# A change to a kernel

A Trainium2 kernel in Tile. Each change is traced through the code before it is run; then its result is given, and at the end why.

## The inputs

From the reference program:

~~~python
kernel_name = 'mk_adj_ffn_d2_adj_256_032f1b'
~~~

The reference program's inputs, by name, type and shape:

~~~text
x: float32 [128, 64, 256]
adj: int32 [128, 64, 64]
L0_gnn_W: float32 [256, 256]
L0_gnn_a: float32 [512, 1]
L0_ffn_router_w: float32 [8, 256]
L0_ffn_w1: float32 [8, 256, 256]
L0_ffn_b1: float32 [8, 256]
L0_ffn_w2: float32 [8, 256, 256]
L0_ffn_b2: float32 [8, 256]
L1_gnn_W: float32 [256, 256]
L1_gnn_a: float32 [512, 1]
L1_ffn_Wg: float32 [256, 8]
L1_ffn_bg: float32 [8]
L1_ffn_bias: float32 [8]
L1_ffn_W1: float32 [8, 256, 512]
L1_ffn_b1: float32 [8, 512]
L1_ffn_W2: float32 [8, 512, 256]
L1_ffn_b2: float32 [8, 256]
~~~

## The kernel

This version passes the check below.

~~~python
from contextlib import ExitStack
import concourse.bass as bass
import concourse.tile as tile
from concourse import mybir
from concourse.masks import make_identity, make_upper_triangular
from concourse._compat import with_exitstack
F32 = mybir.dt.float32
I32 = mybir.dt.int32
AF = mybir.ActivationFunctionType
ALU = mybir.AluOpType
AX = mybir.AxisListType
SP = mybir.EngineType.SP
ORDERED = {SP, mybir.EngineType.PE, mybir.EngineType.DVE, mybir.EngineType.Activation}
P = 128
NG = 64
D = 256
KD = D // P
E = 8
TT = 4
TB = TT * P
NEG_BIG = 9000000000000000.0
LN_EPS = 1e-5
ALPHA = 0.2
SL = 256
ST = SL // P
ROW = [D + 2, D + 4]
META = D
@with_exitstack
def adj_ffn_kernel(
    ctx: ExitStack,
    tc: tile.TileContext,
    x: bass.AP,
    adj: bass.AP,
    gnn_w: list,
    gnn_a: list,
    router: list,
    w1: list,
    b1: list,
    w2: list,
    b2: list,
    bg: bass.AP,
    gbias: bass.AP,
    out: bass.AP,
):
    nc = tc.nc
    N = x.shape[0]
    NT = N // P
    NB = N // TB
    CUT = NB // 2 + 1
    CAP = N + 2 * SL
    SB = 2 * TB // SL
    FIRST = 3
    LAG = 2
    SR = SB * LAG
    SF = SR + E - 1
    KS = (2 * LAG + 2) * SB // 2
    HC = [w.shape[2] // P for w in w1]
    O2 = [KD * h * P for h in HC]
    OB2 = [o + h * D for o, h in zip(O2, HC)]
    OB1 = [o + D for o in OB2]
    WC = [o + h for o, h in zip(OB1, HC)]
    const = ctx.enter_context(tc.tile_pool(name="const", bufs=1))
    work = ctx.enter_context(tc.tile_pool(name="work", bufs=3))
    small = ctx.enter_context(tc.tile_pool(name="small", bufs=2))
    slot = ctx.enter_context(tc.tile_pool(name="slot", bufs=2))
    ps_c = ctx.enter_context(tc.tile_pool(name="ps_c", bufs=2, space=bass.MemoryType.PSUM))
    ps_s = ctx.enter_context(tc.tile_pool(name="ps_s", bufs=1, space=bass.MemoryType.PSUM))
    x_t = x.rearrange("(b t p) d -> b p t d", t=TT, p=P)
    adj_t = adj.rearrange("(b t p) j -> b p t j", t=TT, p=P)
    out_t = out.rearrange("(b t p) d -> b p t d", t=TT, p=P)
    def dram(name, shape):
        return nc.dram_tensor(name, shape, F32, kind="Internal").ap()
    lists = [dram(f"lists{l}", (E * CAP + E * SL, ROW[l])) for l in range(2)]
    bcat = [dram(f"bcat{l}", (E, P, D + HC[l])) for l in range(2)]
    mid = dram("mid", (N, D))
    res = [dram(f"res{i}", (2 * N, D)) for i in range(2)]
    mid_t = mid.rearrange("(b t p) d -> b p t d", t=TT, p=P)
    res_t = [r.rearrange("(b t p k) d -> b p t (k d)", t=TT, p=P, k=2) for r in res]
    sums_t = [mid_t, out_t]
    def part(b):
        return int(b >= CUT)
    ctx.enter_context(tc.manual_schedule(engines=ORDERED))
    ident = const.tile([P, P], F32, name="ident")
    make_identity(nc, ident)
    imod = const.tile([P, NG], F32, name="imod")
    nc.gpsimd.tensor_tensor(imod, ident[:, 0:NG], ident[:, NG : 2 * NG], ALU.add)
    same = const.tile([P, P], F32, name="same")
    nc.gpsimd.memset(same, 0.0)
    for g in range(2):
        r = slice(g * NG, (g + 1) * NG)
        nc.gpsimd.memset(same[r, r], 1.0)
    nhalf = const.tile([P, TT], F32, name="nhalf")
    nc.gpsimd.memset(nhalf, -0.5)
    before = const.tile([P, P], F32, name="before")
    make_upper_triangular(nc, before, 1.0, diag=False)
    ones = const.tile([P, P], F32, name="ones")
    nc.gpsimd.memset(ones, 1.0)
    order = const.tile([P, E], F32, name="order")
    eidx = const.tile([P, 2 * E + 1], F32, name="eidx")
    start = const.tile([P, E], F32, name="start")
    upto = const.tile([P, E, E], F32, name="upto")
    nc.gpsimd.memset(upto, 0.0)
    for e in range(E):
        nc.gpsimd.memset(order[:, e : e + 1], float(E - e))
        nc.gpsimd.memset(start[:, e : e + 1], float(e * CAP))
        nc.gpsimd.memset(upto[:, e, 0 : e + 1], 1.0)
    for e in range(2 * E + 1):
        nc.gpsimd.memset(eidx[:, e : e + 1], float(e))
    pad = const.tile([P, ST, ROW[1]], F32, name="pad")
    nc.gpsimd.memset(pad, 0.0)
    nc.gpsimd.memset(pad[:, :, META : META + 1], float(2 * N))
    nc.gpsimd.memset(pad[:, :, META + 1 : META + 2], -1.0)
    pT_bd = [const.tile([P, TT, P], F32, name=f"pT_bd{i}") for i in range(3)]
    for t in pT_bd:
        nc.gpsimd.memset(t, 0.0)
    gw, av = [], []
    def load_gw(l):
        gw.append(const.tile([P, KD, D + 2], F32, name=f"gw{l}"))
        av.append(const.tile([P, KD, 2], F32, name=f"av{l}"))
        nc.sync.dma_start(
            out=gw[l][:, :, 0:D], in_=gnn_w[l].rearrange("(k p) f -> p k f", p=P)
        )
        nc.sync.dma_start(out=av[l], in_=gnn_a[l])
    def make_gw(l):
        wt = work.tile([P, KD, D], F32, tag="xt", name=f"wt{l}", bufs=2)
        for o in range(KD):
            pt = ps_c.tile([P, D], F32, tag="a", name=f"pwt{l}_{o}")
            for k in range(KD):
                nc.tensor.transpose(
                    pt[:, k * P : (k + 1) * P], gw[l][:, k, o * P : (o + 1) * P], ident
                )
            nc.scalar.copy(wt[:, o, :], pt)
        for k in range(KD):
            pa = ps_c.tile([P, 2], F32, tag="a", name=f"pa{l}_{k}")
            for o in range(KD):
                nc.tensor.matmul(
                    pa,
                    lhsT=wt[:, o, k * P : (k + 1) * P],
                    rhs=av[l][:, o, :],
                    start=(o == 0),
                    stop=(o == KD - 1),
                )
            nc.scalar.copy(gw[l][:, k, D : D + 2], pa)
    rw = [const.tile([P, KD, E], F32, name=f"rw{l}") for l in range(2)]
    gb2 = const.tile([P, 2, E], F32, name="gb2")
    def load_router():
        for l in range(2):
            nc.sync.dma_start(out=rw[l], in_=router[l].rearrange("(k p) e -> p k e", p=P))
        nc.sync.dma_start(out=gb2[:, 0, :], in_=bg.partition_broadcast(P))
        nc.sync.dma_start(out=gb2[:, 1, :], in_=gbias.partition_broadcast(P))
    def counted(name, shape, pattern, base, mult):
        ti = work.tile(shape, I32, tag="ee", name=f"{name}_i")
        nc.gpsimd.iota(ti, pattern=pattern, base=base, channel_multiplier=mult)
        t = const.tile(shape, F32, name=name)
        nc.vector.tensor_copy(t, ti)
        return t
    def gather_biases(l):
        tb = work.tile([P, E, D + HC[l]], F32, tag="yb", name=f"tb{l}", bufs=2)
        nc.sync.dma_start(
            out=tb[:, :, 0:D],
            in_=b2[l].rearrange("e d -> (e d)").partition_broadcast(P).rearrange(
                "p (e d) -> p e d", e=E
            ),
        )
        nc.sync.dma_start(out=tb[:, :, D : D + HC[l]], in_=b1[l])
        if l == 0:
            nc.vector.tensor_scalar(tb[:, :, 0:D], tb[:, :, 0:D], -2.0, None, ALU.add)
        return tb
    def put_biases(l, tb):
        nc.sync.dma_start(out=bcat[l].rearrange("e p d -> p e d"), in_=tb)
    def ln_stats(xb, name):
        st = small.tile([P, TT, 6], F32, tag="st", name=f"st_{name}")
        mv = small.tile([P, TT, 2], F32, tag="mv", name=f"mv_{name}", bufs=4)
        for t in range(TT):
            nc.vector.bn_stats(st[:, t, :], xb[:, t, :])
            nc.vector.bn_aggr(mv[:, t, :], st[:, t, :])
        ve = small.tile([P, TT], F32, tag="ve", name=f"ve_{name}")
        nc.vector.tensor_scalar(ve, mv[:, :, 1], LN_EPS, None, ALU.add)
        rs = small.tile([P, TT], F32, tag="rs", name=f"rs_{name}", bufs=4)
        nc.gpsimd.tensor_tensor(rs, ve, nhalf, ALU.pow)
        return mv, rs
    def ln_apply(xb, stats, outs, name):
        mv, rs = stats
        nb = small.tile([P, TT], F32, tag="nb", name=f"nb_{name}", bufs=4)
        nc.vector.scalar_tensor_tensor(nb, mv[:, :, 0], -1.0, rs, ALU.mult, ALU.mult)
        for t in range(TT):
            nc.scalar.activation(
                outs(t), xb[:, t, :], AF.Identity, bias=nb[:, t : t + 1], scale=rs[:, t : t + 1]
            )
        return nb
    def transposed(src, tag, ptag, name, both):
        xt = work.tile([P, KD, TB], F32, tag=tag, name=f"xt_{name}", bufs=2)
        for k in range(KD):
            pt = ps_c.tile([P, TB], F32, tag=ptag, name=f"pt_{name}_{k}")
            for t in range(TT):
                nc.tensor.transpose(
                    pt[:, t * P : (t + 1) * P], src[:, t, k * P : (k + 1) * P], ident
                )
            if k % 2 == 0 and not both:
                nc.vector.tensor_copy(xt[:, k, :], pt)
            else:
                nc.scalar.copy(xt[:, k, :], pt)
        return xt
    def attend(l, b, blk):
        name = f"g{l}_{b}"
        xs, yb, ai = blk["in"]
        for i in range(2):
            for t in range(TT * l * i // 2, TT * l * (i + 1) // 2):
                for k in range(2):
                    nc.vector.scalar_tensor_tensor(
                        xs[:, t, :],
                        yb[:, t, k * D : (k + 1) * D],
                        cs[:, b * TT + t, k : k + 1],
                        xs[:, t, :],
                        ALU.mult,
                        ALU.add,
                    )
            yield
        stats = ln_stats(xs, name)
        m = work.tile([P, TT, NG], F32, tag="cap", name=f"cap_{name}")
        nc.gpsimd.tensor_scalar(m, ai, 0.0, -NEG_BIG, ALU.is_le, ALU.mult)
        yield
        xn = work.tile([P, TT, D], F32, tag="xn", name=f"xn_{name}", bufs=2)
        ln_apply(xs, stats, lambda t: xn[:, t, :], name)
        yield
        xt = transposed(xn, "xt", "a", name, l == 0 and b < FIRST)
        yield
        wh = work.tile([P, TT, D + 2], F32, tag="wh", name=f"wh_{name}")
        for t in range(TT):
            pw = ps_c.tile([P, D + 2], F32, tag="a", name=f"pw_{name}_{t}")
            for k in range(KD):
                nc.tensor.matmul(
                    pw,
                    lhsT=xt[:, k, t * P : (t + 1) * P],
                    rhs=gw[l][:, k, :],
                    start=(k == 0),
                    stop=(k == KD - 1),
                )
            nc.scalar.copy(wh[:, t, :], pw)
        yield
        sm2 = work.tile([P, TT, NG], F32, tag="sm2", name=f"sm2_{name}")
        nc.vector.tensor_tensor(
            sm2,
            imod.unsqueeze(1).to_broadcast([P, TT, NG]),
            wh[:, :, D + 1 : D + 2].to_broadcast([P, TT, NG]),
            ALU.mult,
        )
        yield
        pe = ps_c.tile([P, TT, NG], F32, tag="a", name=f"pe_{name}")
        nc.tensor.matmul(pe, lhsT=same, rhs=sm2, start=True, stop=False)
        nc.tensor.matmul(
            pe,
            lhsT=ident,
            rhs=wh[:, :, D : D + 1].to_broadcast([P, TT, NG]),
            start=False,
            stop=True,
        )
        ee = work.tile([P, TT, NG], F32, tag="ee", name=f"ee_{name}")
        if l == 1:
            nc.scalar.copy(ee, pe)
            nc.vector.scalar_tensor_tensor(ee, ee, ALPHA, ee, ALU.mult, ALU.max)
            nc.vector.tensor_tensor(ee, ee, m, ALU.add)
        else:
            nc.vector.tensor_tensor(ee, pe, m, ALU.add)
        mx = small.tile([P, TT], F32, tag="emx", name=f"emx_{name}")
        nc.vector.tensor_reduce(mx, ee, AX.X, ALU.max, negate=True)
        sm = small.tile([P, TT], F32, tag="esm", name=f"esm_{name}")
        for t in range(TT):
            nc.scalar.activation(
                ee[:, t, :], ee[:, t, :], AF.Exp, bias=mx[:, t : t + 1],
                accum_out=sm[:, t : t + 1],
            )
        yield
        rc = small.tile([P, TT], F32, tag="erc", name=f"erc_{name}")
        nc.vector.reciprocal(rc, sm)
        nc.vector.tensor_tensor(ee, ee, rc.unsqueeze(2).to_broadcast([P, TT, NG]), ALU.mult)
        yield
        pp = ps_c.tile([NG, TT, P], F32, tag="a", name=f"pp_{name}")
        for t in range(TT):
            nc.tensor.transpose(pp[:, t, :], ee[:, t, :], ident)
        pT = pT_bd[(NB * l + b) % 3]
        nc.vector.tensor_copy(pT[0:NG, :, 0:NG], pp[:, :, 0:NG])
        nc.scalar.copy(pT[NG:P, :, NG:P], pp[:, :, NG:P])
        yield
        po, ex = [], []
        for h in range(TT // 2):
            po.append(ps_c.tile([P, 2, D], F32, tag="a", name=f"po_{name}_{h}"))
            for j in range(2):
                nc.tensor.matmul(
                    po[h][:, j, :],
                    lhsT=pT[:, 2 * h + j, :],
                    rhs=wh[:, 2 * h + j, 0:D],
                    start=True,
                    stop=True,
                )
            ex.append(work.tile([P, 2, D], F32, tag="ex", name=f"ex_{name}_{h}"))
            nc.scalar.activation(ex[h], po[h], AF.Exp)
        yield
        xb = work.tile([P, TT, D], F32, tag="xb", name=f"xb_{name}")
        blk["xb"] = xb
        rs = [slice(2 * h, 2 * h + 2) for h in range(TT // 2)]
        for h, r in enumerate(rs):
            nc.vector.scalar_tensor_tensor(xb[:, r, :], po[h], 0.0, xs[:, r, :], ALU.max, ALU.add)
        yield
        for h, r in enumerate(rs):
            nc.vector.scalar_tensor_tensor(
                xb[:, r, :], ex[h], 1.0, xb[:, r, :], ALU.min, ALU.add
            )
    def largest(lg, name):
        mx = small.tile([P, TT], F32, tag="mx", name=f"mx_{name}", bufs=4)
        nc.vector.tensor_reduce(mx, lg, AX.X, ALU.max)
        eq = small.tile([P, TT, E], F32, tag="eq", name=f"eq_{name}")
        nc.vector.tensor_tensor(
            eq, lg, mx.unsqueeze(2).to_broadcast([P, TT, E]), ALU.is_equal
        )
        nc.vector.tensor_tensor(
            eq, eq, order.unsqueeze(1).to_broadcast([P, TT, E]), ALU.mult
        )
        mo = small.tile([P, TT], F32, tag="mo", name=f"mo_{name}", bufs=4)
        nc.vector.tensor_reduce(mo, eq, AX.X, ALU.max)
        oh = small.tile([P, TT, E], F32, tag="oh", name=f"oh_{name}", bufs=4)
        nc.vector.tensor_tensor(
            oh, eq, mo.unsqueeze(2).to_broadcast([P, TT, E]), ALU.is_equal
        )
        return mx, mo, oh
    cs = const.tile([P, NT, 2], F32, name="cs")
    base = [start, start]
    done = [None, None]
    written = [[], []]
    filled = [[], []]
    summed = []
    def unordered(group, ins, keep=()):
        tc.declare_no_dep(
            ins.ins, group=group, keep=[i.ins for i in keep], reason="different rows"
        )
        tc.add_to_no_dep_group(group, ins.ins)
    def route(l, b, blk):
        name = f"r{l}_{b}"
        xb = blk["xb"]
        stats = ln_stats(xb, name)
        yield
        tn = work.tile([P, TT, ROW[1]], F32, tag="tn", name=f"tn_{name}")
        nb = ln_apply(xb, stats, lambda t: tn[:, t, 0:D], name)
        if l == 0:
            rs1 = small.tile([P, TT], F32, tag="rs1", name=f"rs1_{name}")
            nc.vector.tensor_scalar(rs1, stats[1], 1.0, None, ALU.add)
        yield
        tT = transposed(tn, "tT", "r", name, l == 0 and b < FIRST)
        yield
        pl = ps_c.tile([P, TT, E], F32, tag="r", name=f"pl_{name}")
        for t in range(TT):
            for k in range(KD):
                nc.tensor.matmul(
                    pl[:, t, :],
                    lhsT=tT[:, k, t * P : (t + 1) * P],
                    rhs=rw[l][:, k, :],
                    start=(k == 0),
                    stop=(k == KD - 1),
                )
        lg = small.tile([P, TT, E], F32, tag="lg", name=f"lg_{name}")
        if l == 0:
            nc.vector.tensor_copy(lg, pl)
        else:
            nc.vector.tensor_tensor(lg, pl, gb2[:, 0:1, :].to_broadcast([P, TT, E]), ALU.add)
            nc.vector.tensor_tensor(lg, lg, gb2[:, 1:2, :].to_broadcast([P, TT, E]), ALU.add)
        m1, o1, oh1 = largest(lg, f"{name}a")
        if l == 0:
            for t in range(TT):
                nc.scalar.activation(
                    xb[:, t, :], xb[:, t, :], AF.Identity, bias=nb[:, t : t + 1],
                    scale=rs1[:, t : t + 1],
                )
        ins = nc.gpsimd.dma_start(out=sums_t[l][b], in_=xb)
        if l == 1:
            unordered("sums", ins)
            summed.append(ins)
        yield
        l2 = small.tile([P, TT, E], F32, tag="l2", name=f"l2_{name}")
        nc.vector.scalar_tensor_tensor(l2, oh1, -1e30, lg, ALU.mult, ALU.add)
        m2, o2, oh2 = largest(l2, f"{name}b")
        mm = small.tile([P, TT, E], F32, tag="mm", name=f"mm_{name}")
        nc.vector.tensor_tensor(mm, oh1, oh2, ALU.add)
        q = small.tile([P, TT], F32, tag="q", name=f"q_{name}")
        nc.vector.tensor_tensor(q, m2, m1, ALU.subtract)
        yield
        nc.scalar.activation(q, q, AF.Exp)
        yield
        r = slice(b * TT, (b + 1) * TT)
        c1 = small.tile([P, TT], F32, tag="c1", name=f"c1_{name}")
        nc.vector.tensor_scalar(c1, q, 1.0, None, ALU.add)
        nc.vector.tensor_scalar(
            tn[:, :, META + 1 : META + 2], o1.unsqueeze(2), -1.0, float(E), ALU.mult, ALU.add
        )
        if l == 0:
            nc.vector.tensor_copy(tn[:, :, META : META + 1], token2[:, r].unsqueeze(2))
            w1st, w2nd, less = cs[:, r, 0:1], cs[:, r, 1:2], 0.0
        else:
            nc.vector.tensor_copy(tn[:, :, META : META + 1], token[:, r].unsqueeze(2))
            w1st, w2nd, less = tn[:, :, META + 2 : META + 3], tn[:, :, META + 3 : META + 4], 1.0
        nc.vector.reciprocal(w1st, c1.unsqueeze(2))
        nc.vector.scalar_tensor_tensor(
            w2nd, q.unsqueeze(2), less, w1st, ALU.subtract, ALU.mult
        )
        yield
        pn = ps_c.tile([P, 2, TT * E], F32, tag="r", name=f"pn_{name}")
        mf = mm.rearrange("p t e -> p (t e)")
        nc.tensor.matmul(pn[:, 0, :], lhsT=before, rhs=mf, start=True, stop=True)
        nc.tensor.matmul(pn[:, 1, :], lhsT=ones, rhs=mf, start=True, stop=True)
        at = small.tile([P, TT + 1, E], F32, tag="at", name=f"at_{name}", bufs=3)
        nc.vector.tensor_copy(at[:, 0, :], base[l])
        for t in range(TT):
            nc.vector.tensor_tensor(
                at[:, t + 1, :], at[:, t, :], pn[:, 1, t * E : (t + 1) * E], ALU.add
            )
        base[l] = at[:, TT, :]
        ps = small.tile([P, TT, E], F32, tag="ps", name=f"ps_{name}")
        nc.vector.tensor_tensor(
            ps, pn[:, 0, :].rearrange("p (t e) -> p t e", e=E), at[:, 0:TT, :], ALU.add
        )
        pos = small.tile([P, 2, TT], F32, tag="pos", name=f"pos_{name}")
        for k, oh in enumerate((oh1, oh2)):
            nc.vector.tensor_tensor(oh, oh, ps, ALU.mult)
            nc.vector.tensor_reduce(pos[:, k, :], oh, AX.X, ALU.add)
        ix = small.tile([P, 2, TT], I32, tag="ix", name=f"ix_{name}")
        nc.vector.tensor_copy(ix, pos)
        yield
        wr = []
        for t in range(TT):
            for k in range(2):
                ins = nc.gpsimd.indirect_dma_start(
                    out=lists[l],
                    out_offset=bass.IndirectOffsetOnAxis(ap=ix[:, k, t : t + 1], axis=0),
                    in_=tn[:, t, 0 : ROW[l]],
                    in_offset=None,
                )
                unordered(f"lists{l}", ins, keep=filled[l])
                wr.append(ins)
        written[l].append(wr)
        yield
        if b - (CUT if b >= CUT and l == 0 else 0) >= LAG:
            slots.take(l, b, SB, plan(l, f"p{l}_{b}", SB))
        if b == NB - 1 or (l == 0 and b == CUT - 1):
            bi = small.tile([P, E], I32, tag="bi", name=f"bi{l}_{b}")
            nc.vector.tensor_copy(bi, base[l])
            yield
            for e in range(0, E, 2):
                fill_up(l, bi, range(e, e + 2))
                yield
            slots.take(l, b, SF, rests(l, f"p{l}_{b}r"), True)
    def fill_up(l, bi, es):
        wr = []
        for e in es:
            r = nc.values_load(
                bi[0:1, e : e + 1], engines=[SP], min_val=0, max_val=E * CAP - SL,
                skip_runtime_bounds_check_because="a list ends within its room",
            )
            ins = nc.sync.dma_start(
                out=lists[l][bass.ds(r, SL), :].rearrange("(t p) d -> p t d", p=P),
                in_=pad[:, :, 0 : ROW[l]],
            )
            unordered(f"lists{l}", ins)
            wr.append(ins)
        written[l].append(wr)
        filled[l].extend(wr)
    def waiting(lf, name):
        gt = small.tile([P, E, KS], F32, tag="gt", name=f"gt_{name}")
        nc.vector.tensor_tensor(
            gt,
            lf.unsqueeze(2).to_broadcast([P, E, KS]),
            steps.unsqueeze(1).to_broadcast([P, E, KS]),
            ALU.is_gt,
        )
        ns = small.tile([P, E], F32, tag="ns", name=f"ns_{name}", bufs=3)
        nc.vector.tensor_reduce(ns, gt, AX.X, ALU.add)
        return ns
    def summed_up(out, ns, name):
        cu = small.tile([P, E, E], F32, tag="cu", name=f"cu_{name}")
        nc.vector.tensor_tensor(cu, upto, ns.unsqueeze(1).to_broadcast([P, E, E]), ALU.mult)
        nc.vector.tensor_reduce(out, cu, AX.X, ALU.add)
    def took(l, ns, name):
        du = small.tile([P, E + 1], F32, tag="du", name=f"du2_{name}", bufs=3)
        nc.vector.tensor_copy(du[:, E : E + 1], done[l][:, E : E + 1])
        nc.vector.tensor_tensor(du[:, 0:E], done[l][:, 0:E], ns, ALU.add)
        done[l] = du
    def plan(l, name, n):
        if done[l] is None:
            du = small.tile([P, E + 1], F32, tag="du", name=f"du_{name}", bufs=3)
            nc.vector.tensor_scalar(du, eidx[:, 0 : E + 1], float(CAP // SL), None, ALU.mult)
            done[l] = du
        lf = small.tile([P, E], F32, tag="lf", name=f"lf_{name}")
        nc.vector.scalar_tensor_tensor(lf, done[l][:, 0:E], -float(SL), base[l], ALU.mult, ALU.add)
        nc.vector.tensor_scalar(lf, lf, float(SL - 1), None, ALU.subtract)
        ns = waiting(lf, name)
        cum = small.tile([P, E], F32, tag="cum", name=f"cum_{name}")
        summed_up(cum, ns, name)
        ge = small.tile([P, n, E], F32, tag="ge", name=f"ge_{name}")
        nc.vector.tensor_tensor(
            ge,
            cum.unsqueeze(1).to_broadcast([P, n, E]),
            snum[:, 0:n].unsqueeze(2).to_broadcast([P, n, E]),
            ALU.is_le,
        )
        es = small.tile([P, SF], F32, tag="es", name=f"es_{name}", bufs=5)
        nc.vector.tensor_reduce(es[:, 0:n], ge, AX.X, ALU.add)
        pv = small.tile([P, E], F32, tag="pv", name=f"pv_{name}")
        nc.vector.tensor_tensor(pv, cum, ns, ALU.subtract)
        w = small.tile([P, E], F32, tag="w", name=f"w_{name}")
        nc.vector.tensor_tensor(w, done[l][:, 0:E], pv, ALU.subtract)
        nc.vector.tensor_tensor(
            ge,
            eidx[:, 0:E].unsqueeze(1).to_broadcast([P, n, E]),
            es[:, 0:n].unsqueeze(2).to_broadcast([P, n, E]),
            ALU.is_equal,
        )
        nc.vector.tensor_tensor(ge, ge, w.unsqueeze(1).to_broadcast([P, n, E]), ALU.mult)
        us = small.tile([P, SF], F32, tag="us", name=f"us_{name}")
        nc.vector.tensor_reduce(us[:, 0:n], ge, AX.X, ALU.add)
        tab = small.tile([P, 2, SF], I32, tag="tab", name=f"tab_{name}", bufs=5)
        nc.vector.tensor_tensor(tab[:, 0, 0:n], us[:, 0:n], snum[:, 0:n], ALU.add)
        nc.vector.tensor_scalar(tab[:, 1, 0:n], es[:, 0:n], float(E - 1), None, ALU.min)
        tk = small.tile([P, E], F32, tag="tk", name=f"tk_{name}")
        nc.vector.tensor_scalar(tk, pv, -1.0, float(n), ALU.mult, ALU.add)
        nc.vector.scalar_tensor_tensor(tk, tk, 0.0, ns, ALU.max, ALU.min)
        took(l, tk, name)
        return es, tab, sum(written[l], [])
    def rests(l, name):
        lf = small.tile([P, E], F32, tag="lf", name=f"lf_{name}")
        nc.vector.scalar_tensor_tensor(lf, done[l][:, 0:E], -float(SL), base[l], ALU.mult, ALU.add)
        ns = waiting(lf, name)
        nc.vector.tensor_scalar(lf, lf, float(P), None, ALU.subtract)
        pairs = waiting(lf, f"{name}p")
        cc = small.tile([P, 2 * E], F32, tag="cc", name=f"cc_{name}", bufs=1)
        nc.vector.tensor_scalar(cc[:, 0:E], pairs, 2.0, None, ALU.mult)
        nc.vector.tensor_tensor(cc[:, E : 2 * E], ns, pairs, ALU.subtract)
        cum = small.tile([P, 2 * E], F32, tag="cum2", name=f"cum_{name}", bufs=1)
        summed_up(cum[:, 0:E], cc[:, 0:E], f"{name}p")
        summed_up(cum[:, E : 2 * E], cc[:, E : 2 * E], name)
        nc.vector.tensor_scalar(
            cum[:, E : 2 * E], cum[:, E : 2 * E], cum[:, E - 1 : E], None, ALU.add
        )
        np_ = small.tile([P, 1], F32, tag="np", name=f"np_{name}", bufs=1)
        nc.vector.tensor_scalar(np_, cum[:, E - 1 : E], 0.5, None, ALU.mult)
        at = small.tile([P, SF], F32, tag="hat", name=f"hat_{name}", bufs=1)
        nc.vector.scalar_tensor_tensor(at, sful, np_, snum, ALU.min, ALU.add)
        ge = work.tile([P, SF, 2 * E + 1], F32, tag="ee", name=f"ge_{name}")
        nc.vector.tensor_tensor(
            ge[:, :, 0 : 2 * E],
            cum.unsqueeze(1).to_broadcast([P, SF, 2 * E]),
            at.unsqueeze(2).to_broadcast([P, SF, 2 * E]),
            ALU.is_le,
        )
        vs = small.tile([P, SF], F32, tag="vs", name=f"vs_{name}", bufs=1)
        nc.vector.tensor_reduce(vs, ge[:, :, 0 : 2 * E], AX.X, ALU.add)
        w = small.tile([P, 2 * E + 1], F32, tag="w2", name=f"w_{name}", bufs=1)
        nc.vector.tensor_tensor(w[:, 0 : 2 * E], cc, cum, ALU.subtract)
        for i in range(2):
            wi = w[:, i * E : (i + 1) * E]
            nc.vector.scalar_tensor_tensor(wi, done[l][:, 0:E], 2.0, wi, ALU.mult, ALU.add)
        nc.vector.tensor_tensor(w[:, E : 2 * E], w[:, E : 2 * E], cc[:, 0:E], ALU.add)
        nc.vector.tensor_scalar(
            w[:, 2 * E : 2 * E + 1], done[l][:, E : E + 1], 2.0, -2.0 * SR, ALU.mult, ALU.add
        )
        nc.vector.tensor_tensor(
            ge,
            eidx.unsqueeze(1).to_broadcast([P, SF, 2 * E + 1]),
            vs.unsqueeze(2).to_broadcast([P, SF, 2 * E + 1]),
            ALU.is_equal,
        )
        nc.vector.tensor_tensor(
            ge, ge, w.unsqueeze(1).to_broadcast([P, SF, 2 * E + 1]), ALU.mult
        )
        us = small.tile([P, SF], F32, tag="us", name=f"us_{name}")
        nc.vector.tensor_reduce(us, ge, AX.X, ALU.add)
        tab = small.tile([P, 2, SF], I32, tag="tab", name=f"tab_{name}", bufs=5)
        nc.vector.tensor_tensor(tab[:, 0, :], us, at, ALU.add)
        es = small.tile([P, SF], F32, tag="es", name=f"es_{name}", bufs=5)
        nc.vector.tensor_scalar(es, vs, float(E), -float(E), ALU.is_ge, ALU.mult)
        nc.vector.tensor_tensor(es, es, vs, ALU.add)
        nc.vector.tensor_scalar(tab[:, 1, :], es, float(E - 1), None, ALU.min)
        took(l, ns, name)
        bu = small.tile([P, E], F32, tag="bu", name=f"bu_{name}")
        nc.vector.tensor_scalar(bu, done[l][:, 0:E], float(SL), None, ALU.mult)
        base[l] = bu
        return es, tab, sum(written[l], [])
    def fetch(sl, name):
        l, rows = sl["l"], P if sl["rest"] else SL
        xg = slot.tile([P, ST, ROW[1]], F32, tag="xg", name=f"xg_{name}", bufs=8)
        for s, r in sl["of"]:
            n = (r.stop - r.start) * P
            u = nc.values_load(
                sl["tab"][0:1, 0, s : s + 1], engines=[SP], min_val=0,
                max_val=(E * CAP + E * SL - n) // rows,
                skip_runtime_bounds_check_because="the plan's places are within the lists",
            )
            ins = nc.sync.dma_start(
                out=xg[:, r, 0 : ROW[l]],
                in_=lists[l][bass.ds(u * rows, n), :].rearrange("(t p) d -> p t d", p=P),
            )
            unordered(f"lists{l}", ins, keep=sl["filled"])
        return xg
    class Slots:
        def __init__(self):
            self.all = []
            self.need = []
            self.nf = self.nw = self.nx = self.nh = self.ny = 0
            self.limit = 0
            self.ready = None
            self.last = []
        def take(self, l, b, n, plan, rest=False):
            es, tab, ins = plan
            slots = [[(s, slice(0, ST))] for s in range(SR if rest else n)]
            if rest:
                for i, s in enumerate(range(SR, n, ST)):
                    of = [(s + t, slice(t, t + 1)) for t in range(min(ST, n - s))]
                    slots.insert(2 * i + 1 if s + ST <= n else len(slots), of)
            for of in slots:
                self.all.append(
                    {"l": l, "of": of, "es": es, "tab": tab, "filled": ins, "wc": [],
                     "part": part(b), "sums": list(summed), "rest": rest,
                     "st": of[-1][1].stop}
                )
                self.need.extend((len(self.all) - 1, s) for s, _ in of)
        def fetch(self):
            self.limit = self.nf
            while self.nf < min(len(self.all), self.ny + 8):
                sl = self.all[self.nf]
                sl["xg"] = fetch(sl, f"s{self.nf}")
                self.nf += 1
        def weights(self):
            k, s = self.need[self.nw]
            sl = self.all[k]
            l = sl["l"]
            e = nc.values_load(
                sl["tab"][0:1, 1, s : s + 1], engines=[SP], min_val=0, max_val=E - 1,
                skip_runtime_bounds_check_because="the plan's experts are below E",
            )
            wc = slot.tile([P, WC[l]], F32, tag="wc", name=f"wc_s{self.nw}", bufs=4)
            self.nw += 1
            nc.sync.dma_start(
                out=wc[:, 0 : O2[l]].rearrange("p (k f) -> p k f", k=KD),
                in_=w1[l][bass.ds(e, 1), :, :].rearrange("o (k p) f -> p (o k) f", p=P),
            )
            nc.sync.dma_start(
                out=wc[:, O2[l] : OB2[l]].rearrange("p (k f) -> p k f", k=HC[l]),
                in_=w2[l][bass.ds(e, 1), :, :].rearrange("o (k p) f -> p (o k) f", p=P),
            )
            nc.sync.dma_start(
                out=wc[:, OB2[l] : WC[l]],
                in_=bcat[l][bass.ds(e, 1), :, :].rearrange("o p f -> (o p) f"),
            )
            sl["wc"].append(wc)
        def ahead(self):
            used = sum(len(sl["of"]) for sl in self.all[: self.ny])
            while self.nw < min(used + 4, len(self.need)):
                self.weights()
        def x(self):
            k = self.nx
            if k == min(self.limit, self.nf) or k > self.nh + 1:
                return
            self.nx += 1
            sl = self.all[k]
            self.ahead()
            xg = sl["xg"]
            px = ps_s.tile([P, KD, SL], F32, tag="px", name=f"px_s{k}")
            st, rest, whole = sl["st"], sl["rest"], len(sl["of"]) == 1
            for c in range(KD):
                for t in range(st):
                    nc.tensor.transpose(
                        px[:, c, t * P : (t + 1) * P], xg[:, t, c * P : (c + 1) * P], ident
                    )
            xT = slot.tile([P, KD, SL], F32, tag="xT", name=f"xT_s{k}")
            nc.vector.tensor_copy(xT[:, :, 0 : st * P], px[:, :, 0 : st * P])
            sl["xT"] = xT
            to = slot.tile([P, ST], I32, tag="to", name=f"to_s{k}", bufs=8)
            sl["to"] = to[:, 0:st]
            at, first, s = xg[:, 0:st, META], xg[:, 0:st, META + 1], sl["of"][0][0]
            if whole:
                ne, by = first, sl["es"][:, s : s + 1]
            else:
                ne, by = slot.tile([P, ST], F32, tag="ne", name=f"ne_s{k}"), 0.0
                nc.vector.tensor_tensor(ne, first, sl["es"][:, s : s + ST], ALU.not_equal)
            if sl["l"] == 0:
                nc.vector.scalar_tensor_tensor(sl["to"], ne, by, at, ALU.not_equal, ALU.add)
                return
            if rest:
                sl["place"] = place[:, 0:st] if whole else place[:, 0:1].to_broadcast([P, ST])
                free = slot.tile([P, ST], F32, tag="free", name=f"free_s{k}")
                nc.vector.tensor_tensor(free[:, 0:st], at, sl["place"], ALU.subtract)
                le = slot.tile([P, ST, SL], F32, tag="le", name=f"le_s{k}", bufs=1)
                for _, r in sl["of"]:
                    n = (r.stop - r.start) * P
                    for t in range(r.start, r.stop):
                        nc.vector.tensor_scalar(
                            le[:, t, 0:n], places[:, 0:n], free[:, t : t + 1], None, ALU.is_ge
                        )
                sl["le"] = le
            else:
                nc.vector.tensor_copy(sl["to"], at)
            cf = slot.tile([P, ST], F32, tag="cf", name=f"cf_s{k}", bufs=6)
            sl["cf"] = cf
            nc.vector.scalar_tensor_tensor(
                cf[:, 0:st], ne, by, xg[:, 0:st, META + 3], ALU.not_equal, ALU.mult
            )
            nc.vector.tensor_tensor(cf[:, 0:st], cf[:, 0:st], xg[:, 0:st, META + 2], ALU.add)
        def spare(self, k):
            sl = self.all[k]
            st = sl["st"]
            at = sl["xg"][:, 0:st, META]
            le = sl["le"]
            pu = ps_c.tile([P, ST], F32, tag="r", name=f"pu_s{k}")
            for _, r in sl["of"]:
                for u in range(r.start, r.stop):
                    c = (u - r.start) * P
                    for t in range(r.start, r.stop):
                        nc.tensor.matmul(
                            pu[:, u : u + 1],
                            lhsT=le[:, t, c : c + P],
                            rhs=ones[:, 0:1],
                            start=(t == r.start),
                            stop=(t == r.stop - 1),
                        )
            ix = slot.tile([P, ST], F32, tag="ix", name=f"ix_s{k}")
            ix = ix[:, 0:st]
            nc.vector.scalar_tensor_tensor(ix, sl["place"], -2.0 * N, pu[:, 0:st], ALU.add, ALU.add)
            nc.vector.scalar_tensor_tensor(ix, at, 2.0 * N, ix, ALU.is_equal, ALU.mult)
            nc.vector.tensor_tensor(sl["to"], ix, at, ALU.add)
        def h(self):
            k = self.nh
            self.weighted()
            if k == self.nx or k == self.ny + 2:
                return
            self.nh += 1
            sl = self.all[k]
            l = sl["l"]
            wc, xT = sl["wc"], sl["xT"]
            hT = slot.tile([P, HC[l], SL], F32, tag="hT", name=f"hT_s{k}")
            for f in range(0, HC[l], 2):
                ph = ps_s.tile([P, 2, SL], F32, tag="ph", name=f"ph_s{k}_{f}", bufs=2)
                cols = [slice(r.start * P, r.stop * P) for _, r in sl["of"]]
                for j in range(2):
                    for w, r in zip(wc, cols):
                        for c in range(KD):
                            o = c * HC[l] * P + (f + j) * P
                            nc.tensor.matmul(
                                ph[:, j, r],
                                lhsT=w[:, o : o + P],
                                rhs=xT[:, c, r],
                                start=(c == 0),
                                stop=(c == KD - 1),
                            )
                for j in range(2):
                    for w, r in zip(wc, cols):
                        nc.scalar.activation(
                            hT[:, f + j, r], ph[:, j, r], AF.Gelu if l == 0 else AF.Relu,
                            bias=w[:, OB1[l] + f + j : OB1[l] + f + j + 1],
                        )
            sl["hT"] = hT
            if l == 1 and sl["rest"]:
                self.spare(k)
        def y(self):
            k = self.ny
            self.weighted()
            if k == self.nh:
                return
            self.ny += 1
            sl = self.all[k]
            l = sl["l"]
            wc, hT = sl["wc"], sl["hT"]
            py = ps_s.tile([P, ST, D], F32, tag="py", name=f"py_s{k}")
            ys = slot.tile([P, ST, D], F32, tag="ys", name=f"ys_s{k}", bufs=4)
            for w, (_, r) in zip(wc, sl["of"]):
                for t in range(r.start, r.stop):
                    for f in range(HC[l]):
                        nc.tensor.matmul(
                            py[:, t, :],
                            lhsT=hT[:, f, t * P : (t + 1) * P],
                            rhs=w[:, O2[l] + f * D : O2[l] + (f + 1) * D],
                            start=(f == 0),
                            stop=(f == HC[l] - 1),
                        )
                nc.vector.tensor_tensor(
                    ys[:, r, :],
                    py[:, r, :],
                    w[:, OB2[l] : OB1[l]].unsqueeze(1).to_broadcast([P, r.stop - r.start, D]),
                    ALU.add,
                )
            sl["ys"] = ys
            for t in range(sl["st"]):
                if l == 0:
                    ins = nc.gpsimd.indirect_dma_start(
                        out=res[sl["part"]],
                        out_offset=self.row(sl, t),
                        in_=ys[:, t, :],
                        in_offset=None,
                        bounds_check=2 * N - 1,
                        oob_is_err=False,
                    )
                    unordered(f"res{sl['part']}", ins)
            if l == 1:
                self.ready = k
            self.ahead()
        def row(self, sl, t):
            return bass.IndirectOffsetOnAxis(ap=sl["to"][:, t : t + 1], axis=0)
        def weighted(self):
            k = self.ready
            if k is None:
                return
            self.ready = None
            sl = self.all[k]
            ys, cf = sl["ys"], sl["cf"]
            now = []
            for t in range(sl["st"]):
                nc.scalar.activation(
                    ys[:, t, :], ys[:, t, :], AF.Identity, scale=cf[:, t : t + 1]
                )
                ins = nc.gpsimd.indirect_dma_start(
                    out=out,
                    out_offset=self.row(sl, t),
                    in_=ys[:, t, :],
                    in_offset=None,
                    compute_op=ALU.add,
                )
                both = now if len(sl["of"]) > 1 else []
                unordered("sums", ins, keep=self.last + sl["sums"] + both)
                now.append(ins)
            self.last = now
    def load_block(l, b, first=None):
        tag, bufs = ("yb", 2) if l == 0 and b == FIRST else ("xs", 3)
        xs = work.tile([P, TT, D], F32, tag=tag, name=f"xs{l}_{b}", bufs=bufs)
        yb = None
        nc.sync.dma_start(out=xs, in_=(mid_t if l else x_t)[b])
        if first:
            first()
        if l:
            yb = work.tile([P, TT, 2 * D], F32, tag="yb", name=f"yb{l}_{b}", bufs=2)
            nc.sync.dma_start(out=yb, in_=res_t[part(b)][b])
        ai = work.tile([P, TT, NG], I32, tag="adj", name=f"adj{l}_{b}")
        nc.sync.dma_start(out=ai, in_=adj_t[b])
        return xs, yb, ai
    def rest_of_lists(l):
        for e in range(E):
            r = E * CAP + e * SL
            nc.sync.dma_start(
                out=lists[l][r : r + SL, :].rearrange("(t p) d -> p t d", p=P),
                in_=pad[:, :, 0 : ROW[l]],
            )
    slots = Slots()
    blks = [{"l": l, "b": b} for l in range(2) for b in range(NB)]
    def there(i):
        return 0 <= i < len(blks) and blks[i]
    def load(i, first=None):
        if there(i):
            k = blks[i]
            if k["l"]:
                assert all(s["l"] or s["part"] != part(k["b"]) for s in slots.all[slots.ny :])
            k["in"] = load_block(k["l"], k["b"], first)
            k["a"] = attend(k["l"], k["b"], k)
    def a(i, n=1):
        if there(i):
            for _ in range(n):
                next(blks[i]["a"], None)
    def r(i, n=1):
        if there(i):
            k = blks[i]
            if "r" not in k:
                k["r"] = route(k["l"], k["b"], k)
            for _ in range(n):
                next(k["r"], None)
    h, y, x = slots.h, slots.y, slots.x
    load(0, lambda: load_gw(0))
    load(1)
    load(2)
    load_router()
    load(FIRST)
    a(0, 3)
    make_gw(0)
    a(0)
    a(1, 3)
    token2 = counted("token2", [P, NT], [[2 * P, NT]], 0, 2)
    token = counted("token", [P, NT], [[P, NT]], 0, 1)
    place = counted("place", [P, ST], [[P, ST]], 0, 1)
    att = lambda b: [(a, b, 2)] + [(a, b)] * 8 + [(a, b, 2), (a, b)]
    chains = [
        (0, att(0)[3:] + [(r, 0)] * 10),
        (1, att(1)[2:] + [(r, 1)] * 10),
        (2, att(2) + [(r, 2)] * 9),
        (8, att(3) + [(r, 3)] * 2),
        (12, [(a, 4, 2), (a, 4), (a, 4)]),
    ]
    turn = 0
    while any(c for _, c in chains):
        for first, chain in chains:
            if turn >= first and chain:
                stage, *what = chain.pop(0)
                stage(*what)
        if turn == 2:
            places = counted("places", [P, SL], [[1, SL]], 0, 0)
            steps = counted("steps", [P, KS], [[SL, KS]], 0, 0)
            snum = counted("snum", [P, SF], [[1, SF]], 0, 0)
            sful = const.tile([P, SF], F32, name="sful")
            nc.vector.tensor_scalar(sful, snum, float(SR), None, ALU.min)
            tb = gather_biases(0)
        if turn == 5:
            put_biases(0, tb)
            load_gw(1)
            tb = gather_biases(1)
            put_biases(1, tb)
        if turn in (6, 8):
            load(4 + (turn - 6) // 2)
        if turn == 11:
            make_gw(1)
            for l in range(2):
                rest_of_lists(l)
        turn += 1
    r(2, 2)
    slots.fetch()
    slots.ahead()
    for t in range(FIRST, len(blks)):
        n = t + 1
        more = slots.nf - slots.ny > SB or len(slots.all) - slots.ny > SB
        if t + 3 != NB:
            load(t + 3)
        a(n)
        h()
        x()
        a(n)
        r(t - 1)
        a(n)
        h()
        r(t)
        slots.fetch()
        if more:
            x()
        a(n)
        r(t)
        early = n < len(blks) and blks[n]["l"] == 1
        if t + 2 != NB:
            a(t + 2)
        if early:
            a(n)
        y()
        r(t - 1)
        if t + 2 != NB:
            a(t + 2)
        if not early:
            a(n)
        (h if more else x)()
        r(t)
        a(n)
        y()
        r(t - 1)
        a(t + 2, 1 + 2 * (t + 2 == NB))
        if more:
            x()
        a(n)
        r(t)
        x()
        h()
        r(t - 1)
        a(n)
        if more:
            y()
        x()
        r(t - 1)
        a(n)
        h()
        r(n)
        y()
        a(t + 2)
        r(t - 1)
        r(t)
        r(t)
        y()
        slots.fetch()
        x()
        r(n)
        r(t)
        if t + 3 == NB:
            load(t + 3)
    r(len(blks) - 1)
    slots.fetch()
    h()
    x()
    while slots.ny < len(slots.all):
        h()
        x()
        y()
        r(len(blks) - 1)
        slots.fetch()
    slots.weighted()
def kernel(**inputs):
    import numpy as _np
    import concourse.bacc as _bacc
    from concourse.bass_utils import run_bass_kernel_spmd as _run
    a = {n: _np.ascontiguousarray(v) for n, v in inputs.items()}
    def laid(v):
        return _np.ascontiguousarray(v)
    def scores(v):
        return laid(v.reshape(2, KD, P).transpose(2, 1, 0))
    def hidden(v):
        return laid(v.reshape(E, -1, P).transpose(2, 0, 1))
    nc = _bacc.Bacc("TRN2", target_bir_lowering=False, num_devices=1)
    arrays = {}
    def given(name, v):
        arrays[f"in_{name}_dram"] = v
        return nc.dram_tensor(
            f"in_{name}_dram", v.shape, mybir.dt.from_np(v.dtype), kind="ExternalInput"
        ).ap()
    n, g, d = a["x"].shape
    args = [
        given("x", a["x"].reshape(n * g, d)),
        given("adj", a["adj"].reshape(n * g, g)),
        [given(f"gnn_w{l}", a[f"L{l}_gnn_W"]) for l in range(2)],
        [given(f"gnn_a{l}", scores(a[f"L{l}_gnn_a"])) for l in range(2)],
        [given("router0", laid(a["L0_ffn_router_w"].T)), given("router1", a["L1_ffn_Wg"])],
        [given("w1_0", a["L0_ffn_w1"]), given("w1_1", a["L1_ffn_W1"])],
        [given("b1_0", hidden(a["L0_ffn_b1"])), given("b1_1", hidden(a["L1_ffn_b1"]))],
        [given("w2_0", a["L0_ffn_w2"]), given("w2_1", a["L1_ffn_W2"])],
        [given("b2_0", a["L0_ffn_b2"]), given("b2_1", a["L1_ffn_b2"])],
        given("bg", a["L1_ffn_bg"]),
        given("bias", a["L1_ffn_bias"]),
    ]
    out = nc.dram_tensor("out_dram", (n * g, d), F32, kind="ExternalOutput").ap()
    with tile.TileContext(nc) as tc:
        adj_ffn_kernel(tc, *args, out)
    r = _run(nc, [arrays], core_ids=[0])
    return r.results[0]["out_dram"].reshape(n, g, d)
~~~

## The check

Each version is built for the chip and then run in the instruction-level simulator with its race detector on. The run must end, and the outputs must be finite and agree with the reference within bounds. A version can fail by a data race, a semaphore race, a deadlock, NaN or inf, wrong values, a read of memory that it has not written, or a refusal by the build. The simulator fills memory that was never written with NaN and refuses most reads of bytes that still belong to an earlier tile. Tile gives a tile its slot at its first write; tiles of one tag take their slots in the order in which the code first writes them, while other ready work may be reordered; a deadlock over slots is found when the kernel is built. The race detector takes semaphore waits and drains, with what follows from them, as order. Queue order serves between TensorE's matmuls and transposes, except in the row-tile case below; on another engine it does not order a compute instruction's write after an earlier compute instruction's read, whatever the distance. It also counts as data races, when nothing orders them, two engines on one PSUM bank and 32-partition quadrant, reads included; two matmuls from different row tiles of one tiling mode into one bank and quadrant; and two Pool instructions in which different Q7 cores both read or both write the same 16 partitions, the cores being counted from each operand's start partition. A wait on an engine's compute instruction covers its earlier compute instructions. Most reads of SBUF or PSUM bytes last written under another tensor's name are refused, padding included.

## Change 1, to the kernel above

~~~diff
--- before.py
+++ after.py
@@ -443,10 +443,10 @@
             bi = small.tile([P, E], I32, tag="bi", name=f"bi{l}_{b}")
             nc.vector.tensor_copy(bi, base[l])
             yield
-            for e in range(0, E, 2):
+            for e, at in zip(range(0, E, 2), rests(l, f"p{l}_{b}r")):
                 fill_up(l, bi, range(e, e + 2))
                 yield
-            slots.take(l, b, SF, rests(l, f"p{l}_{b}r"), True)
+            slots.take(l, b, SF, (*at, sum(written[l], [])), True)
     def fill_up(l, bi, es):
         wr = []
         for e in es:
@@ -532,6 +532,7 @@
         cc = small.tile([P, 2 * E], F32, tag="cc", name=f"cc_{name}", bufs=1)
         nc.vector.tensor_scalar(cc[:, 0:E], pairs, 2.0, None, ALU.mult)
         nc.vector.tensor_tensor(cc[:, E : 2 * E], ns, pairs, ALU.subtract)
+        yield
         cum = small.tile([P, 2 * E], F32, tag="cum2", name=f"cum_{name}", bufs=1)
         summed_up(cum[:, 0:E], cc[:, 0:E], f"{name}p")
         summed_up(cum[:, E : 2 * E], cc[:, E : 2 * E], name)
@@ -542,6 +543,7 @@
         nc.vector.tensor_scalar(np_, cum[:, E - 1 : E], 0.5, None, ALU.mult)
         at = small.tile([P, SF], F32, tag="hat", name=f"hat_{name}", bufs=1)
         nc.vector.scalar_tensor_tensor(at, sful, np_, snum, ALU.min, ALU.add)
+        yield
         ge = work.tile([P, SF, 2 * E + 1], F32, tag="ee", name=f"ge_{name}")
         nc.vector.tensor_tensor(
             ge[:, :, 0 : 2 * E],
@@ -551,6 +553,7 @@
         )
         vs = small.tile([P, SF], F32, tag="vs", name=f"vs_{name}", bufs=1)
         nc.vector.tensor_reduce(vs, ge[:, :, 0 : 2 * E], AX.X, ALU.add)
+        yield
         w = small.tile([P, 2 * E + 1], F32, tag="w2", name=f"w_{name}", bufs=1)
         nc.vector.tensor_tensor(w[:, 0 : 2 * E], cc, cum, ALU.subtract)
         for i in range(2):
@@ -581,7 +584,7 @@
         bu = small.tile([P, E], F32, tag="bu", name=f"bu_{name}")
         nc.vector.tensor_scalar(bu, done[l][:, 0:E], float(SL), None, ALU.mult)
         base[l] = bu
-        return es, tab, sum(written[l], [])
+        yield es, tab
     def fetch(sl, name):
         l, rows = sl["l"], P if sl["rest"] else SL
         xg = slot.tile([P, ST, ROW[1]], F32, tag="xg", name=f"xg_{name}", bufs=8)
@@ -612,7 +615,8 @@
             if rest:
                 for i, s in enumerate(range(SR, n, ST)):
                     of = [(s + t, slice(t, t + 1)) for t in range(min(ST, n - s))]
-                    slots.insert(2 * i + 1 if s + ST <= n else len(slots), of)
+                    k = (ST + 1) * i + ST if l == 0 else 2 * i + 1 if len(of) > 1 else len(slots)
+                    slots.insert(k, of)
             for of in slots:
                 self.all.append(
                     {"l": l, "of": of, "es": es, "tab": tab, "filled": ins, "wc": [],
~~~

### Trace

1. Hunks in order.
 - `route`: the fill loop becomes `zip(range(0, E, 2), rests(...))`, and `take` gets `(*at, sum(written[l], []))`.
 - `rests`: three bare yields, after `cc`, after `at` (tag hat) and after `vs`. The `return` becomes `yield es, tab`. Tags touched: lf, gt, ns, cc, cum2, np, hat, ee, vs, w2, us, tab, es, du, bu.
 - `take`: the insertion index of half-slot entries changes for l == 0.

2. Does the zip end with the right value? `range(0, 8, 2)` gives 0, 2, 4, 6. The range is advanced first, then the generator. Trip 1 runs to the yield after `cc` (at = None), trip 2 to the one after hat, trip 3 to the one after `vs`, and trip 4 to `yield es, tab`. The fifth attempt exhausts the range without resuming the generator. `at` is then the pair, and `*at` unpacks into `es, tab, ins`.

3. Is `at`, the earlier tile name in `route`, damaged? `base[l] = at[:, TT, :]` took its view before the rebinding, and `ps` was already emitted. No later line of this route reads the old name.

4. Are all fills recorded? The fourth `fill_up(l, bi, range(6, 8))` runs before its yield, and `take` follows on the next resume. `sum(written[l], [])` therefore holds every scatter and all eight pad DMAs, so `keep=sl["filled"]` keeps the fetch ordering. Total yields in `route` are unchanged: one after `bi`, four in the loop.

5. Could base or done change while `rests` is suspended? `base[l]` is read only in trip 1 (`lf`), right after `bi` was made, so earlier than before. `done[l]` is read in trips 1 and 4. A `plan` in between would corrupt it, but the next route has b = CUT, where b - CUT = 0 is below LAG = 2; after b = NB-1 of layer 0 the next routes are l = 1, b = 0 and 1, also below LAG. This block's own plan precedes `bi`. `base[l] = bu` is now set before the fourth fill, one resume earlier than it was. The fills use `bi`, a separate copy, so they do not see the rounded base.

6. Could the next block scatter over a list before the last pad fill? The fill positions in the call sequence are unmoved, and scatters carry `keep=filled[l]`. An earlier `bu` only gives that block the rounded base sooner.

7. Do held tiles lose slots? `ns` lives from trip 1 to `took` in trip 4; its tag has three buffers and is written only by `waiting`, which only plan and rests call. cc, cum2, hat and w2 have one buffer, but two `rests` never overlap. `ge` in tag ee (three buffers) is written in trip 3 and last read in trip 4. Only one attend tile or so is first written between adjacent `r` calls; a third would be needed to come back to its slot. Its size is 15*17 = 255 floats against 256, so there is no growth.

8. Is `ge` written before read? Trip 3 writes and reduces 0:2E; trip 4 rewrites all 2E+1 columns with `is_equal` before the multiply. `w[:, 2E]` is written before the broadcast. These are the same DVE lines in the same order.

9. es and tab (five buffers) are taken one resume earlier. The tile five back belongs to a plan several blocks old, while each pass of the main loop calls `y` several times. Its readers are in all likelihood already emitted.

10. Insertion by hand: SB = 4, SR = 8, SF = 15, ST = 2; s = 8, 10, 12, 14 with lengths 2, 2, 2, 1. Layer 0 indices are 2, 5, 8, 11. Before the last insert the list has 11 entries, so 11 appends. The order is W W H W W H W W H W W H. For layer 1, `len(of) > 1` equals the old `s + ST <= n`, giving 1, 3, 5 and the end.

11. Does the new order break weights? `need` is extended in the same order as `all`. `h` runs entry k only if k is at most ny+1, so two entries need at most 4 wc tiles; `ahead` loads to used + 4, with four buffers. Releases are emitted before each reload, which closes the deadlock question.

12. Does order affect results in layer 0? Each entry scatters to its own rows of `res`, with pads above 2N-1 dropped by `bounds_check`. Entry count stays 12, so `ny`, the load assertion and the xg depth of eight behave alike. The single half still has st = 1, and `spare` is layer 1 only.

13. Forecast: nothing found fails. The riskiest new access is `done[l]` and `ns` read in trip 4 after three suspensions; the LAG test before `slots.take` closes it. Remaining doubt lies in tile lifetimes across the interleaving. A pass is expected.

Verdict before the run: it passes the check (chance of passing: 90 in 100).

### Result

The version passed the check. It also gave the right result on a Trainium2 chip.

## Why change 1 passed

A near version produced NaN or inf:

~~~text
NonfiniteError: lists0 has 23478 nan elements, 35.546875%
~~~

From that version to this one:

~~~diff
--- before.py
+++ after.py
@@ -544,4 +544,5 @@
         at = small.tile([P, SF], F32, tag="hat", name=f"hat_{name}", bufs=1)
         nc.vector.scalar_tensor_tensor(at, sful, np_, snum, ALU.min, ALU.add)
+        yield
         ge = work.tile([P, SF, 2 * E + 1], F32, tag="ee", name=f"ge_{name}")
         nc.vector.tensor_tensor(
~~~

The fills and the plan now share one `zip(range(0, E, 2), rests(...))`, and `zip` stops at its shorter side. This Python rule, applied to the printed code, decides the case. The range gives 0, 2, 4 and 6, so `rests` must yield at least four times, and the fourth value must be the pair. In this version the yields come after `cc`, after `at` (tag `hat`), after `vs`, and at `yield es, tab`. `fill_up(l, bi, range(6, 8))` therefore runs, and `*at` unpacks the pair.

The near version lacks only the yield after `hat`. Its third value is already the pair. On the fourth trip the generator is exhausted, the loop ends without error, and `take` still gets a valid pair. Experts 6 and 7 get no pad rows behind their lists.

The message fits. 23478 is 91 × 258, and 35.546875% of 256 × 258 = 66048 is 23478. So a fetch of SL = 256 rows of `ROW[0]` = 258 met 91 rows never written, likely past the end of list 6 or 7; the message does not name the list.

The `keep` lists are complete too, since the fourth `fill_up` precedes `sum(written[l], [])`. The near version on a chip: not run.

The trace in hindsight. The forecast was right. Steps 2 and 4 decided it: four range values against four yields, and all eight pad DMAs issued before `take`. The trace did not say what a missing yield would do, and its last step named `done[l]` and `ns` as riskiest rather than this count.

No step that the verdict rests on is false. Step 1's list of tags leaves out `cu`, which `summed_up` writes in trip 2; it is read at once and not held over a yield. Step 5's "right after `bi` was made" passes over the yield between `bi` and the first trip. Its LAG test closes `done[l]`; for `base[l]`, which every route rewrites, the trace did not walk the turns. Steps 7 ("or so") and 9 ("in all likelihood") rested on estimates. The pass settles these doubts for the inputs run, and the chip run also gave the right result.

To carry over. When a loop of needed writes is zipped with a generator, count the yields against the loop's trips, and check that the last trip receives the final value: one yield too few silently drops the last writes.
